# A change to a kernel

A Trainium2 kernel in raw Bass. Each change is traced through the code before it is run; then its result is given, and at the end why.

## The inputs

From the reference program:

~~~python
kernel_name = 'mk_hybrid_d1_jaxref_r8_ed8d17'
~~~

The reference program's inputs, by name, type and shape:

~~~text
L0_attn_a_hidden_states: float32 [2, 2048, 128]
L0_attn_a_Wq: float32 [1024, 128]
L0_attn_a_bq: float32 [1024]
L0_attn_a_Wk: float32 [1024, 128]
L0_attn_a_bk: float32 [1024]
L0_attn_a_Wv: float32 [1024, 128]
L0_attn_a_bv: float32 [1024]
L0_attn_a_Wo: float32 [128, 1024]
L0_attn_a_bo: float32 [128]
L0_attn_b_W: float32 [128, 384]
L0_ffn_w_router: float32 [128, 8]
L0_ffn_w1: float32 [8, 128, 512]
L0_ffn_b1: float32 [8, 512]
L0_ffn_w2: float32 [8, 512, 128]
L0_ffn_b2: float32 [8, 128]
~~~

## The kernel

This version passes the check below. Parts that the changes do not touch are left out, as marked.

~~~python
from contextlib import ExitStack
import concourse.bass as bass
from concourse import mybir
F32 = mybir.dt.float32
U32 = mybir.dt.uint32
I32 = mybir.dt.int32
F32R = mybir.dt.float32r
ALU = mybir.AluOpType
ACT = mybir.ActivationFunctionType
AX_X = mybir.AxisListType.X
P = 128
BATCH, SEQ, HID = 2, 2048, 128
TILES = BATCH * SEQ // P
SB_TILES = 4
SB = SB_TILES * P
NSB = TILES // SB_TILES
SB_PER_BATCH = NSB // BATCH
EPS = 1e-5
HEADS, HD = 16, 64
CHUNKS = HEADS * HD // P
QBUF = 4
NEG = -1e30
EXPERTS, FFN, TOPK = 8, 512, 2
STEP = 8
HCHUNKS = FFN // P
GROUP = 2 * P
GROUPS = TILES * P * TOPK // GROUP + EXPERTS
BLOCKS = TILES * P // GROUP
ROUNDS = GROUPS // STEP
XBLOCKS = (EXPERTS - 1) * BLOCKS + GROUPS
PART = 8
ZERO_DMAS = XBLOCKS // 4
ROW = HID + 2
NOWHERE = 1 << 20
MASKED = 2.0 ** 53
BTILES = SEQ // P
START = 1
class Memory:
    def __init__(self, nc, ctx):
        self.nc, self.ctx = nc, ctx
    def sb(self, name, shape, dt=F32):
        return self.ctx.enter_context(self.nc.sbuf_tensor(name, shape, dt))
    def psum(self, name, shape, dt=F32):
        return self.ctx.enter_context(self.nc.psum_tensor(name, shape, dt))
    def sem(self, name):
        return self.ctx.enter_context(self.nc.semaphore(name))
class Chain:
    def __init__(self, eng, sem):
        self.eng, self.sem, self.base, self.n = eng, sem, 0, 0
    def enter(self, start, i, per):
        self.base, self.n = start + i * per, 0
    def mark(self, ins):
        self.n += 1
        return ins.then_inc(self.sem, 1)
    def wait(self):
        self.eng.wait_ge(self.sem, START + self.base + self.n)
    def link(self, ins):
        self.mark(ins)
        self.wait()
def stand_alone(eng, s):
    eng.sem_inc(s.s_passed, 1)
NORM = "chain var std xn tp"
ROUTE = NORM + " xs xc lg sh ex both cnt slot total"
EXPERT = "t xT xl w1 w2 h gelu y yb yo"
SIGNALS = {
# ... lines 66 to 72 stand in the diff
}
def window_constants(nc, pool, s):
    nc.gpsimd.memset(s.masks[:, :, :], 0.0).then_inc(s.s_mask, 1)
    pool.wait_ge(s.s_mask, 1)
    nc.gpsimd.affine_select(out=s.masks[:, :, 0:P], in_=s.masks[:, :, 0:P], compare_op=ALU.is_ge, fill=NEG,
                            base=0, pattern=[[0, SB_PER_BATCH], [1, P]], channel_multiplier=-1)
    nc.gpsimd.affine_select(out=s.masks[:, :, P:], in_=s.masks[:, :, P:], compare_op=ALU.is_ge, fill=NEG,
                            base=0, pattern=[[0, SB_PER_BATCH], [-1, P]], channel_multiplier=1).then_inc(s.s_mask, 1)
    pool.wait_ge(s.s_mask, 2)
# ... lines 82 to 97 left out
def norm_stage(nc, sems, tag, s, first=False, router=False, collect=False):
    split = router and not s.split
    with ExitStack() as ctx:
        m = Memory(nc, ctx)
        stats = m.sb(f"stats{tag}", [P, TILES, 6])
        mean = m.sb(f"mean{tag}", [P, TILES])
        rstd = m.sb(f"rstd{tag}", [P, TILES])
        tmp = m.sb(f"tmp{tag}", [P, 6, TILES])
        tp = m.psum(f"tp{tag}", [P, 2, SB])
        S = s.signals[f"norm{tag}"]
# ... lines 108 to 113 left out
            hot, picked = (m.sb(f"{n}{tag}", [P, TOPK, TILES, EXPERTS]) for n in ("hot", "picked"))
# ... lines 115 to 118 left out
            past, skip = (m.sb(f"{n}{tag}", [P, GROUPS, EXPERTS]) for n in ("past", "skip"))
# ... lines 120 to 127 left out
        block = ctx.enter_context(nc.Block())
        SMALL = SB_TILES * EXPERTS
# ... lines 130 to 135 left out
            def _(sp):
                if collect:
                    fetch_outputs(sp, s, got)
                    return
                for to, of in s.late:
                    sp.dma_start(to, of).then_inc(s.s_late, 16)
# ... lines 142 to 164 left out
                nc.vector.tensor_scalar(tmp[:, 5, r], tmp[:, 4, r], EPS, None, ALU.add).then_inc(S["var"], 1)
# ... lines 166 to 176 left out
            def shift(i):
                r = tiles(i)
                dve.wait_ge(S["lg"], START + i + 1)
                logits = lg[:, i % 2, 0:SMALL].rearrange("p (t e) -> p t e", e=EXPERTS)
                ch.link(nc.vector.tensor_reduce(red[:, 0, r], logits, AX_X, ALU.max))
                nc.vector.tensor_tensor(sh[:, r, :], logits, red[:, 0, r].unsqueeze(2).to_broadcast(wide),
                                        ALU.subtract).then_inc(S["sh"], 1)
# ... lines 184 to 207 left out
                dve.sem_inc(S["both"], 1)
# ... lines 209 to 274 left out
                    nc.scalar.activation(tmp[:, 0, tiles(i)], tmp[:, 5, tiles(i)], ACT.Sqrt).then_inc(S["std"], 1)
# ... lines 276 to 282 left out
                                       s.xw[:, 0, tiles(i - 1), 0:HID]).then_inc(S["xc"], 1)
# ... lines 284 to 290 left out
        def _(pe):
# ... lines 292 to 294 left out
            def count(i):
                pe.wait_ge(S["both"], START + i + 1)
                if i >= 2:
                    pe.wait_ge(S["slot"], START + i - 1)
                to = cnt[:, i % 2, 0:SMALL]
                nc.tensor.matmul(to, s.before[:, :], both[:, tiles(i), :].rearrange("p t e -> p (t e)"),
                                 start=True, stop=False)
                nc.tensor.matmul(to, s.ones[:, :], acc[:, tiles(i), :].rearrange("p t e -> p (t e)"),
                                 start=False, stop=True).then_inc(S["cnt"], 1)
# ... lines 304 to 323 left out
            if router:
                pe.wait_ge(S["slot"], START + NSB - 1)
                nc.tensor.matmul(cnt[:, 0, 0:EXPERTS], s.ones[:, :], acc[:, TILES, :], start=True,
                                 stop=True).then_inc(S["total"], 1)
        if first or router:
            @block.gpsimd
            def _(pool):
                if first:
                    window_constants(nc, pool, s)
                    for n, (w, high, low) in enumerate(((s.wq, s.wqh, s.wql), (s.wk, s.wkh, s.wkl))):
                        pool.wait_ge(S["high"], START + n + 1)
# ... lines 335 to 341 stand in the diff
                        pool.wait_ge(S["xc"], START + t // SB_TILES + 1)
                        pool.wait_ge(S["slot"], START + t // SB_TILES + 1)
                    for r in range(TOPK):
                        nc.gpsimd.indirect_dma_start(
# ... lines 346 to 352 stand in the diff
        xh, xl = (m.sb(n, [P, 2, SB], F32R) for n in ("xh", "xl"))
        Q = m.sb("Q", [P, QBUF, SB])
# ... lines 355 to 364 left out
        pj = m.psum("pj", [P, SB])
        ps = m.psum("ps", [P, 2, SB])
        pt = m.psum("pt", [P, 2, 2, 2, P])
        po = m.psum("po", [P, 2, SB])
        pout = m.psum("pout", [P, SB_TILES, P])
        S = s.signals["window"]
        swap = [(w + 16) % 32 for w in range(32)]
        block = ctx.enter_context(nc.Block())
# ... lines 373 to 378 stand in the diff
        def _(pe):
            def project(high, low, c, sb):
                for n, (w, x) in enumerate(((high, xh), (high, xl), (low, xh))):
                    ins = nc.tensor.matmul(pj[:, :], w[:, c, :], x[:, bass.ds(sb % 2, 1), :].rearrange("p o t -> p (o t)"),
# ... lines 383 to 449 left out
            for t in range(SB_TILES):
                nc.tensor.matmul(pout[:, t, :], s.ones[:, :], s.ones[:, :], start=(t == 0), stop=False, skip_group_check=True)
                nc.tensor.matmul(po[:, 1, t * P:(t + 1) * P], s.ones[:, :], s.ones[:, :], start=True, stop=True)
            pe.wait_ge(S["xl"], START + 1)
            for v in range(2):
                project_q(v, v, 0, head=True)
                project_k(v, v, 0)
                if v == 0:
                    pe.wait_ge(S["xs"], START + 1)
                project_v(v, v)
# ... lines 460 to 474 stand in the diff
                                pe.wait_ge(S["xl"], START + vsb + 1)
                            project_q(v, vc, vsb)
                        if b == 1:
                            project_k(v, vc, vsb)
                        if b == 2:
                            if vc == 0:
                                pe.wait_ge(S["xs"], START + vsb + 1)
                            project_v(v, vc)
                        if b == 3:
# ... lines 484 to 489 stand in the diff
            def probabilities(c, b, G):
                act.wait_ge(S["max"], START + 2 * G + 2)
                for h in range(2):
                    nc.scalar.activation(sc[:, b, h, :], sc[:, b, h, :], ACT.Exp, scale=-1.0,
                                         bias=mx[:, b, h:h + 1],
                                         accum_out=ls[:, c % 2, b, h:h + 1]).then_inc(S["p"], 1)
            def read_pt(b, G, first=False):
                act.wait_ge(S["t"], START + G + 1)
# ... lines 498 to 513 left out
            def read_sums(u):
                act.wait_ge(S["r"], START + u + 1 + CHUNKS)
                act.wait_ge(S["norm"], START + u + 1)
                nc.scalar.copy(rT[:, :], pj[:, :]).then_inc(S["r_sb"], 1)
            act.wait_ge(s.s_small, 16 * s.n_small)
            high_x(0)
            for v in range(2):
                read_q(v, v, v0=(v == 0))
                read_k(v, v, v0=(v == 0))
# ... lines 523 to 544 stand in the diff
            def maxima(c, b, G, first=False):
                dve.wait_ge(S["s"], START + G + 1)
                if not first:
                    dve.wait_ge(S["t"], START + G - 3)
                stand_alone(dve, s)
                for h in range(2):
                    nc.vector.tensor_tensor_reduce(sc[:, b, h, :], ps[:, h, 0:2 * P],
                                                   (mask0 if b == 0 else mask)[:, :], -float(HD) ** -0.5, 3e38,
                                                   ALU.add, ALU.min, mx[:, b, h:h + 1]).then_inc(S["max"], 1)
# ... lines 554 to 570 left out
            def invert(u, c):
                dve.wait_ge(S["p"], START + 2 * SB_TILES * (u + 1))
                nc.vector.reciprocal(rs[:, c % 2, :, :], ls[:, c % 2, :, :]).then_inc(S["rs"], 1)
            def normalise(u, c):
                dve.wait_ge(S["pv"], START + SB_TILES * (u + 1))
                dve.wait_ge(S["out"], START + u + 1)
                dve.wait_ge(S["r_sb"], START + u + 1)
                nc.vector.tensor_tensor(oT[:, :], po[:, c % 2, :], rT[:, :], ALU.mult).then_inc(S["norm"], 1)
            def add_out(sb):
                dve.wait_ge(S["out"], START + CHUNKS * sb + 1)
                dve.wait_ge(S["xs"], START + sb + 1)
# ... lines 582 to 587 stand in the diff
            for v in range(2):
                swap_halves(v, 0, "q_sb", v == 0)
                times_cos(0, 0)
                swap_halves(v, 1, "k_sb", v == 0)
                times_cos(0, 1)
                keep_v(v, v)
# ... lines 594 to 601 stand in the diff
                        G = SB_TILES * u + b
                        if b == 1 and c == CHUNKS - 1:
# ... lines 604 to 609 stand in the diff
                            if c == 1:
                                add_out(sb)
                        if b == 1:
                            swap_halves(v, 0, "q_sb")
                            times_cos(vsb, 0)
                        if b == 2:
# ... lines 616 to 632 stand in the diff
            pool.sem_inc(S["k_rdy"], CHUNKS)
            def low_x(sb):
                pool.wait_ge(S["xh"], START + sb + 1)
                stand_alone(pool, s)
                half = [x[:, bass.ds(sb % 2, 1), :].rearrange("p o t -> p (o t)") for x in (xh, xl)]
                nc.gpsimd.tensor_tensor(half[1], s.xT[:, bass.ts(sb % NSB, SB)], half[0].bitcast(F32),
                                        ALU.subtract).then_inc(S["xl"], 1)
# ... lines 640 to 642 left out
                nc.gpsimd.tensor_copy(xs[:, :], s.xT[:, bass.ts(sb % NSB, SB)]).then_inc(S["xs"], 1)
            def add_bias(sb):
                own = s.padded[:, bass.ts(sb + 1, SB_TILES), :]
                nc.gpsimd.tensor_tensor(own, own, s.bo[:, :].unsqueeze(1).to_broadcast([P, SB_TILES, HID]), ALU.add)
# ... lines 647 to 665 left out
            def unit(v, c, sb, spreads=False):
# ... lines 667 to 669 left out
                nc.gpsimd.tensor_copy(K[:, c, 0:P], K[:, c, SB:]).then_inc(S["k_prev"], 1)
                pool.wait_ge(S["v_sb"], START + v + CHUNKS)
                stand_alone(pool, s)
# ... lines 673 to 675 left out
                    spread(v - 2, (c - 2) % CHUNKS)
                rotate(v, c, sb, 1)
            low_x(0)
# ... lines 679 to 695 stand in the diff
        LEAD = 5
        YBUF = 4
        xt = m.sb(f"xt{tag}", [P, STEP, GROUP // P, ROW])
        xh, xl = (m.sb(f"{n}{tag}", [P, 2, GROUP], F32R) for n in ("xh", "xl"))
        w1s = m.sb(f"w1s{tag}", [P, 2, 2, FFN], F32R)
        w2s = m.sb(f"w2s{tag}", [P, 2, HCHUNKS, P])
        hT = m.sb(f"hT{tag}", [P, 2, HCHUNKS, GROUP])
# ... lines 703 to 705 left out
        py = m.psum(f"py{tag}", [P, 2, SB])
        S = s.signals[f"experts{tag}"]
        load, put, nth = s.load, s.put, tag // 2
        xg = s.xg[nth]
        block = ctx.enter_context(nc.Block())
        def steps(eng, body, ahead=None, behind=False):
            def turn(jj):
                es = []
                if ahead is not None:
                    es = [expert(eng, STEP * jj + a) for a in range(STEP + ahead)
                          if not isinstance(jj, int) or STEP * jj + a < GROUPS]
                before = [expert(eng, STEP * jj - 1) if not isinstance(jj, int) or jj > 0 else None] if behind else []
                for k in range(STEP):
                    body(jj, k, *([es[k:]] if es else []), *([(before + es)[k]] if behind else []))
# ... lines 720 to 729 left out
        def place(eng, j):
# ... lines 731 to 737 left out
            def turn(jj):
                gs = [place(sp, STEP * jj + LEAD + a) if not outside(jj, a, LEAD) else None for a in range(STEP)]
                for k in range(STEP):
                    if not outside(jj, k, LEAD):
                        if not outside(jj, k, LEAD - STEP):
                            was = k + LEAD - STEP
                            sp.wait_ge(put[was % STEP], 32 * (nth * ROUNDS + jj + 1 + was // STEP))
                        fetch(gs[k], (k + LEAD) % STEP)
# ... lines 746 to 750 left out
            def turn(jj):
                for k in range(STEP):
                    pool.wait_ge(S["yo"], START + STEP * jj + k + 1)
                    stand_alone(pool, s)
                    for r in range(GROUP // P):
                        nc.gpsimd.indirect_dma_start(
                            out=s.yt, out_offset=bass.IndirectOffsetOnAxis(ap=xt[:, k, r, HID:HID + 1].bitcast(U32), axis=0),
                            in_=yo[:, k % YBUF, r, :], in_offset=None, bounds_check=TOPK * TILES * P - 1,
                            oob_is_err=False).then_inc(put[k], 16)
# ... lines 760 to 764 left out
            def turn(j, k, use):
                pe.wait_ge(load[k % STEP], 16 * (nth * ROUNDS + use))
                for r in range(GROUP // P):
                    ins = nc.tensor.transpose(px[:, r * P:(r + 1) * P], xt[:, k % STEP, r, 0:HID], s.ident[:, :])
                ins.then_inc(S["t"], 1)
# ... lines 770 to 802 left out
            def read(j, k):
                act.wait_ge(S["t"], START + j + 1)
                nc.scalar.copy(xh[:, k % 2, :], px[:, 0:GROUP]).then_inc(S["xT"], 1)
# ... lines 806 to 828 left out
                nc.vector.tensor_copy(w1s[:, k % 2, 1, :], s.w1[:, e, :].bitcast(F32R)).then_inc(S["w1"], 1)
# ... lines 830 to 869 left out
def full_stage(nc, sems, s):
    AHEAD = 7
    UBUF = AHEAD + 3
    with ExitStack() as ctx:
        m = Memory(nc, ctx)
        xs = m.sb("bxs", [P, SEQ])
# ... lines 876 to 878 left out
        U = m.sb("U", [P, UBUF, SB])
# ... lines 880 to 886 left out
        ps = m.psum("bps", [P, 2, SB])
        pt = m.psum("bpt", [P, 2, 4, P])
        po = m.psum("bpo", [P, 2, SB])
        S = s.signals["full"]
        block = ctx.enter_context(nc.Block())
# ... lines 892 to 926 left out
                def turn(g):
                    i, c, k0, n = chunk[g]
                    pe.wait_ge(S["p"], START + NCH * b + g + 1)
                    pe.wait_ge(S["pt"], START + NCH * b + max(g - 1, 0))
                    for t in range(n):
                        ins = nc.tensor.transpose(pt[:, g % 2, t, :], U[:, g % UBUF, t * P:(t + 1) * P], s.ident[:, :])
                    ins.then_inc(S["t"], 1)
# ... lines 934 to 970 left out
                def copy(g):
                    i, c, k0, n = chunk[g]
                    act.wait_ge(S["s"], START + NCH * b + g + 1)
                    if g >= UBUF:
                        act.wait_ge(S["t"], START + NCH * b + g - UBUF + 1)
                    nc.scalar.copy(U[:, g % UBUF, 0:n * P], ps[:, g % 2, 0:n * P]).then_inc(S["copy"], 1)
                def exponentials(g):
                    i, c, k0, n = chunk[g]
                    bias = st[:, i % UBUF, 1:2]
                    if c == 0:
                        act.wait_ge(S["bias"], START + BTILES * b + i + 1)
                        nc.scalar.activation(st[:, i % UBUF, 2:3], s.ones[:, 0:1], ACT.Exp, scale=-MASKED,
                                             bias=bias).then_inc(S["w0"], 1)
                    sl = U[:, g % UBUF, 0:n * P]
                    nc.scalar.activation(sl, sl, ACT.Exp, scale=-MASKED, bias=bias).then_inc(S["p"], 1)
                def read(g):
                    n = chunk[g][3]
                    act.wait_ge(S["t"], START + NCH * b + g + 1)
                    if g >= 2:
                        act.wait_ge(S["pv"], START + NCH * b + g - 1)
                    nc.scalar.copy(pT[:, g % 2, 0:n, :], pt[:, g % 2, 0:n, :]).then_inc(S["pt"], 1)
# ... lines 992 to 1001 left out
        def _(dve):
# ... lines 1003 to 1005 left out
            with dve.Fori(0, BATCH) as b:
                ch.enter(0, b, MARKS)
                dve.wait_ge(S["proj"], START + 12 * b)
                nc.vector.tensor_copy(xs[:, :], s.xT[:, bass.ts(b, SEQ)]).then_inc(S["xs"], 1)
# ... lines 1010 to 1033 left out
                def finish(i):
# ... lines 1035 to 1043 left out
                    if i > 0:
                        dve.wait_ge(S["w0"], START + BTILES * b + i + 1)
                        ins = nc.vector.scalar_tensor_tensor(oo[:, :], pre[:, :], st[:, i % UBUF, 2:3],
# ... lines 1047 to 1066 left out
        def _(pool):
            nc.gpsimd.memset(tri[:, :], 1.0).then_inc(S["tri"], 1)
            pool.wait_ge(S["tri"], START + 1)
            nc.gpsimd.affine_select(out=tri[:, :], in_=tri[:, :], compare_op=ALU.is_ge, fill=0.0, base=0,
                                    pattern=[[1, P]], channel_multiplier=-1).then_inc(S["tri"], 1)
# ... lines 1072 to 1074 left out
def bass_hybrid(nc, hidden, wq, wk, wv, wo, bq, bk, bv, bo, wb, w_router, w1, b1, w2, b2, cos, sin, out):
    with ExitStack() as ctx:
# ... lines 1077 to 1081 left out
        s.slot = m.sb("slot", [P, TOPK, TILES], U32)
        s.emap = m.sb("emap", [P, GROUPS], I32)
        s.gmap = m.sb("gmap", [P, GROUPS], I32)
        s.groupno = m.sb("groupno", [P, GROUPS])
        s.base = m.sb("base", [P, EXPERTS])
        s.before = m.sb("before", [P, P])
        s.xg = [nc.dram_tensor(f"xg{n}", [XBLOCKS, GROUP, ROW], F32, kind="Internal").ap() for n in range(2)]
        s.yt = nc.dram_tensor("yt", [TOPK * TILES * P, HID], F32, kind="Internal").ap()
        s.split = False
        s.b1 = m.sb("b1", [P, EXPERTS * HCHUNKS])
        s.b2 = m.sb("b2", [P, EXPERTS, HID])
        s.w_router = m.sb("w_router", [P, EXPERTS])
        s.wb = m.sb("wb", [P, 3 * HID])
        s.ident = m.sb("ident", [P, P])
        s.ones = m.sb("ones", [P, P])
        s.iota = m.sb("iota", [P, EXPERTS])
        s.bq, s.bk = (m.sb(n, [P, CHUNKS]) for n in ("bq", "bk"))
        s.s_x = [m.sem(f"s_x{i}") for i in range(NSB // 2)]
        s.s_const, s.s_small, s.s_wqkvo, s.s_rope, s.s_late, s_out = (
            m.sem(n) for n in "s_const s_small s_wqkvo s_rope s_late s_out".split())
        s.s_passed = m.sem("s_passed")
        s.load = [m.sem(f"e_load{k}") for k in range(STEP)]
        s.put = [m.sem(f"e_put{k}") for k in range(STEP)]
        s.fetched = [m.sem(f"got{i}") for i in range(NSB)]
# ... lines 1106 to 1112 stand in the diff
            s.wqh, s.wql, s.wkh, s.wkl = (a.sb(n, [P, CHUNKS, P], F32R) for n in ("wqh", "wql", "wkh", "wkl"))
            s.lin, s.rot = (a.sb(n, [P, 2, SB]) for n in ("lin", "rot"))
            s.wq, s.wk = (x[:, :, :].rearrange("p a (b c) -> p (a b) c", c=P) for x in (s.lin, s.rot))
            s.K = a.sb("K", [P, CHUNKS, P + SB])
# ... lines 1117 to 1121 left out
            s.zeros = a.sb("zeros", [P, ROW])
# ... lines 1123 to 1125 left out
            with nc.Block() as block:
                @block.sync
                def _(sp):
# ... lines 1129 to 1138 left out
                def _(pe):
                    for of_stage in s.signals.values():
                        for signal in of_stage.values():
                            pe.sem_inc(signal, START)
                @block.scalar
                def _(act):
                    for to, of in ((s.wq, wq), (s.wk, wk), (s.wv, wv), (s.wo, wo)):
                        act.dma_start(to[:, :, :], of).then_inc(s.s_wqkvo, 16)
                    for to, of in small:
                        act.dma_start(to[:, :], of).then_inc(s.s_small, 16)
                @block.gpsimd
                def _(pool):
                    nc.gpsimd.memset(s.ident[:, :], 0.0).then_inc(s.s_const, 1)
                    pool.wait_ge(s.s_const, 1)
                    nc.gpsimd.affine_select(out=s.ident[:, :], in_=s.ident[:, :], compare_op=ALU.not_equal,
                                            fill=1.0, base=0, pattern=[[-1, P]],
                                            channel_multiplier=1).then_inc(s.s_const, 1)
                    nc.gpsimd.memset(s.before[:, :], 1.0).then_inc(s.s_count, 1)
                    nc.gpsimd.iota(number[:, :], pattern=[[1, GROUPS]], base=0, channel_multiplier=0).then_inc(s.s_count, 1)
                    pool.wait_ge(s.s_count, 2)
# ... lines 1159 to 1164 stand in the diff
                    nc.vector.memset(s.zeros[:, HID:HID + 1].bitcast(U32), NOWHERE)
                    nc.vector.memset(s.zeros[:, HID + 1:], 0.0).then_inc(s.s_zero, 1)
                    nc.vector.memset(s.ones[:, :], 1.0)
                    nc.vector.memset(s.padded[:, 0:SB_TILES, :], 0.0)
                    for e in range(EXPERTS):
# ... lines 1170 to 1176 stand in the diff
                  (s.w2[:, :, :, :], w2.rearrange("e (c p) d -> p e c d", p=P))]
        s.w1h = m.sb("w1h", [P, EXPERTS, FFN], F32R)
        s.xw = m.sb("xw", [P, TOPK, TILES, ROW])
        with nc.Block() as block:
            @block.gpsimd
            def _(pool):
# ... lines 1183 to 1189 stand in the diff
        full_stage(nc, m, s)
        norm_stage(nc, m, 3, s, router=True)
        expert_stage(nc, m, 3, s)
        last_stage(nc, m, s, out, s_out)
def last_stage(nc, sems, s, out, s_out):
    with ExitStack() as ctx:
        m = Memory(nc, ctx)
        got = m.sb("got", [P, TOPK, TILES, P])
        S = s.signals["last"]
        tokens = out.rearrange("b (t p) d -> p (b t) d", p=P)
        block = ctx.enter_context(nc.Block())
        @block.vector
        def _(dve):
            ch = Chain(dve, S["chain"])
            for i in range(NSB):
                combine(nc, ch, s, got, i, 2)
                dve.sem_inc(S["sum"], 1)
        @block.sync
        def _(sp):
            fetch_outputs(sp, s, got)
            for i in range(NSB):
                sp.wait_ge(S["sum"], START + i + 1)
                r = slice(i * SB_TILES, (i + 1) * SB_TILES)
                sp.dma_start(tokens[:, r, :], s.x[:, r, :]).then_inc(s_out, 16)
            sp.wait_ge(s_out, 16 * NSB)
def kernel(**inputs):
# ... lines 1216 to 1222 left out
    rows = (_np.arange(CHUNKS)[:, None] * P + feature[None, :]).reshape(-1)
# ... lines 1224 to 1246 left out
~~~

## The check

Each version is built for the chip and then run in the instruction-level simulator with its race detector on. The run must end, and the outputs must be finite and agree with the reference within bounds. A version can fail by a data race, a semaphore race, a deadlock, NaN or inf, wrong values, a read of memory that it has not written, or a refusal by the build. The simulator fills memory that was never written with NaN and refuses most reads of bytes that still belong to an earlier tile. The race detector takes semaphore waits and drains, with what follows from them, as order. Queue order serves between TensorE's matmuls and transposes, except in the row-tile case below; on another engine it does not order a compute instruction's write after an earlier compute instruction's read, whatever the distance. It also counts as data races, when nothing orders them, two engines on one PSUM bank and 32-partition quadrant, reads included; two matmuls from different row tiles of one tiling mode into one bank and quadrant; and two Pool instructions in which different Q7 cores both read or both write the same 16 partitions, the cores being counted from each operand's start partition. A wait on an engine's compute instruction covers its earlier compute instructions. Most reads of SBUF or PSUM bytes last written under another tensor's name are refused, padding included.

## Change 1, to the kernel above

~~~diff
--- before.py
+++ after.py
@@ -66,7 +66,7 @@
     "norm0": NORM + " xT high",
     "window": "xs xh xl q_ps k_ps v_ps q_sb k_sb v_sb q_sh k_sh q_cos k_cos q_rdy k_rdy "
               "k_prev v_prev s max p t pt pv rs rb r r_sb norm out res chain pool",
-    "norm1": ROUTE + " high", "experts1": EXPERT,
+    "norm1": ROUTE + " high put", "experts1": EXPERT,
     "norm2": NORM + " xT", "full": "xs proj qk v s copy u bias p w0 t pt pv pre pre_sb o chain tri",
     "norm3": ROUTE, "experts3": EXPERT,
     "last": "chain sum",
@@ -335,7 +335,7 @@
                         nc.gpsimd.tensor_tensor(low[:, :, :], w[:, :, :], high[:, :, :].bitcast(F32),
                                                 ALU.subtract)
                     return
-                pool.wait_ge(s.s_zeroed, 16 * 2 * ZERO_DMAS)
+                pool.wait_ge(s.s_zeroed2, 16 * ZERO_DMAS)
                 rows = s.xg[tag // 2].rearrange("j p d -> (j p) d")
                 for t in range(TILES):
                     if t % SB_TILES == 0:
@@ -346,7 +346,228 @@
                             out=rows, out_offset=bass.IndirectOffsetOnAxis(ap=s.slot[:, r, t:t + 1], axis=0),
                             in_=s.xw[:, r, t, :], in_offset=None).then_inc(put, 16)
                 pool.wait_ge(put, 16 * TILES * TOPK)
-def window_stage(nc, sems, s):
+class Router:
+    LINKS = 30
+    def __init__(self, nc, m, s, tag):
+        self.nc, self.s, self.S, self.nth = nc, s, s.signals[f"norm{tag}"], tag // 2
+        small = [P, SB_TILES, EXPERTS]
+        self.stats = m.sb("r_stats", [P, SB_TILES, 6])
+        self.mean, self.rstd = (m.sb(f"r_{n}", [P, SB_TILES]) for n in ("mean", "rstd"))
+        self.tmp = m.sb("r_tmp", [P, 6, SB_TILES])
+        self.xs = m.sb("r_xs", [P, SB])
+        self.xw = m.sb("r_xw", [P, TOPK, SB_TILES, ROW])
+        self.ids = m.sb("r_ids", [P, TOPK, TILES], U32)
+        self.sh, self.ex, self.pr, self.top, self.tf, self.both, self.place = (
+            m.sb(f"r_{n}", small) for n in "sh ex pr top tf both place".split())
+        self.ti = m.sb("r_ti", small, U32)
+        self.red = m.sb("r_red", [P, 3, SB_TILES])
+        self.hot, self.picked = (m.sb(f"r_{n}", [P, TOPK, SB_TILES, EXPERTS]) for n in ("hot", "picked"))
+        self.acc = m.sb("r_acc", [P, SB_TILES + 1, EXPERTS])
+        self.slotf = m.sb("r_slotf", [P, TOPK, SB_TILES])
+        self.slot = m.sb("r_slot", [P, TOPK, SB_TILES], U32)
+    def own(self, g):
+        return self.s.x[:, bass.ts(g, SB_TILES), :]
+    def begin(self, dve, g):
+        self.ch = Chain(dve, self.S["chain"])
+        self.ch.enter(0, g, self.LINKS)
+    def link(self, ins):
+        self.ch.link(ins)
+        stand_alone(self.ch.eng, self.s)
+    def statistics(self, dve, g):
+        nc, tmp, stats = self.nc, self.tmp, self.stats
+        for t in range(SB_TILES):
+            ins = nc.vector.bn_stats(stats[:, t, :], self.s.x[:, bass.ds(g * SB_TILES + t, 1), :].rearrange("p o d -> p (o d)"))
+        self.link(ins)
+        me, mo, ve, vo = (stats[:, :, k] for k in (1, 4, 2, 5))
+        self.ch.mark(nc.vector.tensor_tensor(tmp[:, 0, :], me, mo, ALU.add))
+        self.ch.mark(nc.vector.tensor_tensor(tmp[:, 1, :], me, mo, ALU.subtract))
+        self.link(nc.vector.tensor_tensor(tmp[:, 2, :], ve, vo, ALU.add))
+        self.ch.mark(nc.vector.tensor_scalar(self.mean[:, :], tmp[:, 0, :], 0.5, None, ALU.mult))
+        self.link(nc.vector.scalar_tensor_tensor(tmp[:, 3, :], tmp[:, 1, :], 0.25, tmp[:, 1, :], ALU.mult, ALU.mult))
+        self.link(nc.vector.scalar_tensor_tensor(tmp[:, 4, :], tmp[:, 2, :], 1.0 / HID, tmp[:, 3, :], ALU.mult, ALU.add))
+        nc.vector.tensor_scalar(tmp[:, 5, :], tmp[:, 4, :], EPS, None, ALU.add).then_inc(self.S["var"], 1)
+    def root(self, act, g):
+        act.wait_ge(self.S["var"], START + g + 1)
+        self.nc.scalar.activation(self.tmp[:, 0, :], self.tmp[:, 5, :], ACT.Sqrt).then_inc(self.S["std"], 1)
+    def normalise(self, dve, g):
+        dve.wait_ge(self.S["std"], START + g + 1)
+        stand_alone(dve, self.s)
+        self.link(self.nc.vector.reciprocal(self.rstd[:, :], self.tmp[:, 0, :]))
+        dve.wait_ge(self.S["put"], START + 16 * TOPK * SB_TILES * g)
+        stand_alone(dve, self.s)
+        for t in range(SB_TILES):
+            ins = self.nc.vector.tensor_scalar(
+                self.xw[:, 0, t, 0:HID], self.s.x[:, bass.ds(g * SB_TILES + t, 1), :].rearrange("p o d -> p (o d)"),
+                self.mean[:, t:t + 1], self.rstd[:, t:t + 1], ALU.subtract, ALU.mult)
+        ins.then_inc(self.S["xn"], 1)
+    def turn(self, pe, g, tp):
+        pe.wait_ge(self.S["xn"], START + g + 1)
+        for t in range(SB_TILES):
+            ins = self.nc.tensor.transpose(tp[:, t * P:(t + 1) * P], self.xw[:, 0, t, 0:HID], self.s.ident[:, :])
+        ins.then_inc(self.S["tp"], 1)
+    def read(self, act, g, tp):
+        act.wait_ge(self.S["tp"], START + g + 1)
+        self.nc.scalar.copy(self.xs[:, :], tp).then_inc(self.S["xs"], 1)
+    def logits(self, pe, g, lg):
+        pe.wait_ge(self.S["xs"], START + g + 1)
+        for t in range(SB_TILES):
+            ins = self.nc.tensor.matmul(lg[:, t * EXPERTS:(t + 1) * EXPERTS], self.xs[:, t * P:(t + 1) * P],
+                                        self.s.w_router[:, :], start=True, stop=True)
+        ins.then_inc(self.S["lg"], 1)
+    def shift(self, dve, g, lg):
+        dve.wait_ge(self.S["lg"], START + g + 1)
+        stand_alone(dve, self.s)
+        logits = lg.rearrange("p (t e) -> p t e", e=EXPERTS)
+        self.link(self.nc.vector.tensor_reduce(self.red[:, 0, :], logits, AX_X, ALU.max))
+        self.nc.vector.tensor_tensor(self.sh[:, :, :], logits, self.red[:, 0, :].unsqueeze(2).to_broadcast(
+            [P, SB_TILES, EXPERTS]), ALU.subtract).then_inc(self.S["sh"], 1)
+    def exponentials(self, act, g):
+        act.wait_ge(self.S["sh"], START + g + 1)
+        self.nc.scalar.activation(self.ex[:, :, :], self.sh[:, :, :], ACT.Exp).then_inc(self.S["ex"], 1)
+    def order(self, dve, g):
+        nc, red, wide = self.nc, self.red, [P, SB_TILES, EXPERTS]
+        dve.wait_ge(self.S["ex"], START + g + 1)
+        stand_alone(dve, self.s)
+        self.link(nc.vector.tensor_reduce(red[:, 1, :], self.ex[:, :, :], AX_X, ALU.add))
+        self.link(nc.vector.reciprocal(red[:, 2, :], red[:, 1, :]))
+        self.link(nc.vector.tensor_tensor(self.pr[:, :, :], self.ex[:, :, :],
+                                          red[:, 2, :].unsqueeze(2).to_broadcast(wide), ALU.mult))
+        for t in range(SB_TILES):
+            ins = nc.vector.max(self.top[:, t, :], self.pr[:, t, :])
+        self.link(ins)
+    def choose(self, dve, g):
+        nc, wide, copy = self.nc, [P, SB_TILES, EXPERTS], self.nc.vector.tensor_copy
+        for t in range(SB_TILES):
+            ins = nc.vector.max_index(self.ti[:, t, :], self.top[:, t, :], self.pr[:, t, :])
+        self.ch.mark(ins)
+        for k in range(TOPK):
+            self.ch.mark(copy(self.xw[:, k, :, HID + 1], self.top[:, :, k]))
+        self.link(copy(self.xw[:, :, :, HID].bitcast(U32), self.ids[:, :, bass.ts(g, SB_TILES)]))
+        self.link(copy(self.tf[:, :, :], self.ti[:, :, :]))
+        self.ch.mark(nc.vector.tensor_tensor(self.hot[:, 0, :, :], self.s.iota[:, :].unsqueeze(1).to_broadcast(wide),
+                                             self.tf[:, :, 0:1].to_broadcast(wide), ALU.is_equal))
+        self.link(nc.vector.tensor_tensor(self.hot[:, 1, :, :], self.s.iota[:, :].unsqueeze(1).to_broadcast(wide),
+                                          self.tf[:, :, 1:2].to_broadcast(wide), ALU.is_equal))
+        self.link(nc.vector.tensor_tensor(self.both[:, :, :], self.hot[:, 0, :, :], self.hot[:, 1, :, :], ALU.add))
+    def accumulate(self, dve, g):
+        for t in range(SB_TILES):
+            self.link(self.nc.vector.tensor_tensor(self.acc[:, t + 1, :], self.acc[:, t, :], self.both[:, t, :], ALU.add))
+        dve.sem_inc(self.S["both"], 1)
+    def count(self, pe, g, cnt):
+        pe.wait_ge(self.S["both"], START + g + 1)
+        self.nc.tensor.matmul(cnt, self.s.before[:, :], self.both[:, :, :].rearrange("p t e -> p (t e)"),
+                              start=True, stop=False)
+        self.nc.tensor.matmul(cnt, self.s.ones[:, :], self.acc[:, 0:SB_TILES, :].rearrange("p t e -> p (t e)"),
+                              start=False, stop=True).then_inc(self.S["cnt"], 1)
+    def assign(self, dve, g, cnt):
+        nc, wide = self.nc, [P, SB_TILES, EXPERTS]
+        dve.wait_ge(self.S["cnt"], START + g + 1)
+        stand_alone(dve, self.s)
+        self.ch.mark(nc.vector.tensor_copy(self.acc[:, 0, :], self.acc[:, SB_TILES, :]))
+        self.link(nc.vector.tensor_tensor(self.place[:, :, :], cnt.rearrange("p (t e) -> p t e", e=EXPERTS),
+                                          self.s.base[:, :].unsqueeze(1).to_broadcast(wide), ALU.add))
+    def slots(self, dve, g):
+        nc = self.nc
+        self.ch.mark(nc.vector.tensor_tensor(self.picked[:, 0, :, :], self.hot[:, 0, :, :], self.place[:, :, :], ALU.mult))
+        self.link(nc.vector.tensor_tensor(self.picked[:, 1, :, :], self.hot[:, 1, :, :], self.place[:, :, :], ALU.mult))
+        self.link(nc.vector.tensor_reduce(self.slotf[:, :, :], self.picked[:, :, :, :], AX_X, ALU.add))
+        nc.vector.tensor_copy(self.slot[:, :, :], self.slotf[:, :, :]).then_inc(self.S["slot"], 1)
+        assert self.ch.n == self.LINKS, self.ch.n
+    def second(self, pool, g):
+        pool.wait_ge(self.S["xn"], START + g + 1)
+        stand_alone(pool, self.s)
+        self.nc.gpsimd.tensor_copy(self.xw[:, 1, :, 0:HID], self.xw[:, 0, :, 0:HID]).then_inc(self.S["xc"], 1)
+    def scatter(self, pool, g, tiles):
+        rows = self.s.xg[self.nth].rearrange("j p d -> (j p) d")
+        pool.wait_ge(self.S["xc"], START + g + 1)
+        stand_alone(pool, self.s)
+        pool.wait_ge(self.S["slot"], START + g + 1)
+        stand_alone(pool, self.s)
+        for t in tiles:
+            for r in range(TOPK):
+                self.nc.gpsimd.indirect_dma_start(
+                    out=rows, out_offset=bass.IndirectOffsetOnAxis(ap=self.slot[:, r, t:t + 1], axis=0),
+                    in_=self.xw[:, r, t, :], in_offset=None).then_inc(self.S["put"], 16)
+def tail_stage(nc, sems, s, rt):
+    with ExitStack() as ctx:
+        m = Memory(nc, ctx)
+        few = m.sb("few", [P, 7, EXPERTS])
+        fewi = m.sb("fewi", [P, 2, EXPERTS], I32)
+        past, skip = (m.sb(n, [P, GROUPS, EXPERTS]) for n in ("past", "skip"))
+        emf = m.sb("emf", [P, 3, GROUPS])
+        tp = m.psum("r_tp", [P, SB])
+        lg = m.psum("r_lg", [P, SB])
+        cnt = m.psum("r_cnt", [P, SB])
+        total = m.psum("r_total", [P, SB])
+        S = rt.S
+        g = NSB - 1
+        SMALL = SB_TILES * EXPERTS
+        block = ctx.enter_context(nc.Block())
+        @block.sync
+        def _(sp):
+            for to, of in s.late:
+                sp.dma_start(to, of).then_inc(s.s_late, 16)
+        @block.vector
+        def _(dve):
+            copy = nc.vector.tensor_copy
+            rt.begin(dve, g)
+            rt.statistics(dve, g)
+            rt.normalise(dve, g)
+            rt.shift(dve, g, lg[:, 0:SMALL])
+            rt.order(dve, g)
+            rt.choose(dve, g)
+            rt.accumulate(dve, g)
+            rt.assign(dve, g, cnt[:, 0:SMALL])
+            rt.slots(dve, g)
+            ch = Chain(dve, S["chain"])
+            ch.enter(0, NSB, rt.LINKS)
+            dve.wait_ge(S["total"], START + 1)
+            ch.link(nc.vector.tensor_scalar(fewi[:, 0, :], total[:, 0:EXPERTS], float(GROUP - 1), None, ALU.add))
+            ch.link(nc.vector.tensor_scalar(fewi[:, 1, :], fewi[:, 0, :], GROUP.bit_length() - 1, None,
+                                            ALU.logical_shift_right))
+            ch.link(copy(few[:, 0, :], fewi[:, 1, :]))
+            a, step = 0, 1
+            while step < EXPERTS:
+                ch.mark(copy(few[:, a + 1, 0:step], few[:, a, 0:step]))
+                ch.link(nc.vector.tensor_tensor(few[:, a + 1, step:], few[:, a, step:],
+                                                few[:, a, 0:EXPERTS - step], ALU.add))
+                a, step = a + 1, 2 * step
+            shape = [P, GROUPS, EXPERTS]
+            ch.mark(nc.vector.tensor_scalar(few[:, 4, :], few[:, 0, :], -1.0, float(BLOCKS), ALU.mult, ALU.add))
+            ch.link(nc.vector.tensor_tensor(past[:, :, :], s.groupno[:, :].unsqueeze(2).to_broadcast(shape),
+                                            few[:, a, :].unsqueeze(1).to_broadcast(shape), ALU.is_ge))
+            ch.mark(nc.vector.tensor_reduce(emf[:, 0, :], past[:, :, 0:EXPERTS - 1], AX_X, ALU.add))
+            ch.link(nc.vector.tensor_tensor(skip[:, :, :], past[:, :, :],
+                                            few[:, 4, :].unsqueeze(1).to_broadcast(shape), ALU.mult))
+            ch.link(nc.vector.tensor_reduce(emf[:, 1, :], skip[:, :, 0:EXPERTS - 1], AX_X, ALU.add))
+            ch.link(nc.vector.tensor_tensor(emf[:, 2, :], emf[:, 1, :], s.groupno[:, :], ALU.add))
+            ch.mark(copy(s.emap[:, :], emf[:, 0, :]))
+            ch.mark(copy(s.gmap[:, :], emf[:, 2, :]))
+            for e in range(EXPERTS):
+                dve.wait_ge(S["high"], START + e + 1)
+                nc.vector.tensor_tensor(s.w1[:, e, :].bitcast(F32R), s.w1[:, e, :], s.w1h[:, e, :].bitcast(F32),
+                                        ALU.subtract)
+        @block.scalar
+        def _(act):
+            rt.root(act, g)
+            rt.read(act, g, tp[:, :])
+            rt.exponentials(act, g)
+            act.wait_ge(s.s_late, 64)
+            for e in range(EXPERTS):
+                nc.scalar.copy(s.w1h[:, e, :], s.w1[:, e, :]).then_inc(S["high"], 1)
+        @block.tensor
+        def _(pe):
+            rt.turn(pe, g, tp[:, :])
+            rt.logits(pe, g, lg[:, 0:SMALL])
+            rt.count(pe, g, cnt[:, 0:SMALL])
+            nc.tensor.matmul(total[:, 0:EXPERTS], s.ones[:, :], rt.acc[:, SB_TILES, :], start=True,
+                             stop=True).then_inc(S["total"], 1)
+        @block.gpsimd
+        def _(pool):
+            rt.second(pool, g)
+            rt.scatter(pool, g, range(SB_TILES))
+            pool.wait_ge(S["put"], START + 16 * TOPK * TILES)
+def window_stage(nc, sems, s, rt):
     with ExitStack() as ctx:
         m = Memory(nc, ctx)
         xs = m.sb("xs", [P, SB])
@@ -373,6 +594,10 @@
         def units(sb, c):
             u = CHUNKS * sb + c
             return u, u + 2, (c + 2) % CHUNKS, (sb if c + 2 < CHUNKS else sb + 1)
+        ROOT, TURN, LOGITS, EXPS, COUNT = (2, 2), (3, 2), (4, 0), (4, 1), (6, 0)
+        few = ps[:, 0, 2 * P:2 * P + SB_TILES * EXPERTS]
+        def whole(x):
+            return x.rearrange("p a b c -> p (a b c)")
         def pos(sb):
             return bass.ts(sb % SB_PER_BATCH, SB)
         @block.tensor
@@ -460,15 +685,27 @@
             for b in range(3):
                 scores(0, b, 0, b, first=(b == 0))
             transposes(0, 0, first=True)
-            with pe.Fori(0, NSB) as sb:
+            def turn(sb, routed):
                 for c in range(CHUNKS):
                     u, v, vc, vsb = units(sb, c)
                     for b in range(SB_TILES):
                         G = SB_TILES * u + b
+                        if routed and (c, b) in (LOGITS, COUNT):
+                            for h in range(2):
+                                pe.wait_ge(S["max"], START + 2 * G + 5 + h)
+                            if (c, b) == LOGITS:
+                                rt.logits(pe, sb - 1, few)
+                            else:
+                                rt.count(pe, sb - 1, few)
                         if b == 0:
                             scores(c, 3, u, G + 3)
                         else:
                             scores((c + 1) % CHUNKS, b - 1, u + 1, G + 3)
+                        if routed and (c, b) == TURN:
+                            pe.wait_ge(S["pt"], START + G + 1)
+                            rt.turn(pe, sb - 1, whole(pt[:, b % 2, :, :, :]))
+                        if routed and (c, b - 1) == TURN:
+                            pe.wait_ge(rt.S["xs"], START + sb)
                         transposes((b + 1) % SB_TILES, G + 1)
                         if b == 0:
                             if vc == 0:
@@ -484,6 +721,9 @@
                             turn_sums(u)
                             project_out(u - 1, (c - 1) % CHUNKS, sb)
                         values(c, b, u, G)
+            turn(0, False)
+            with pe.Fori(0, NSB - 1) as i:
+                turn(i + 1, True)
             project_out(CHUNKS * NSB - 1, CHUNKS - 1, NSB - 1)
         @block.scalar
         def _(act):
@@ -523,22 +763,31 @@
             probabilities(0, 0, 0)
             probabilities(0, 1, 1)
             read_pt(0, 0, first=True)
-            with act.Fori(0, NSB) as sb:
+            def turn(sb, routed):
                 for c in range(CHUNKS):
                     u, v, vc, vsb = units(sb, c)
                     for b in range(SB_TILES):
                         G = SB_TILES * u + b
                         probabilities((c + (b + 2) // SB_TILES) % CHUNKS, (b + 2) % SB_TILES, G + 2)
+                        if routed and (c, b) == TURN:
+                            rt.read(act, sb - 1, whole(pt[:, b % 2, :, :, :]))
                         read_pt((b + 1) % SB_TILES, G + 1)
+                        if routed and (c, b) == ROOT:
+                            rt.root(act, sb - 1)
+                        if routed and (c, b) == EXPS:
+                            rt.exponentials(act, sb - 1)
                         if b == 0:
                             read_q(v, vc)
                         if b == 1:
                             read_k(v, vc)
-                        if b == 2 and c == 2:
+                        if b == 2 and c == 4:
                             act.wait_ge(S["k_ps"], START + CHUNKS * sb)
                             high_x(sb + 1)
                         if b == 3:
                             read_sums(u)
+            turn(0, False)
+            with act.Fori(0, NSB - 1) as i:
+                turn(i + 1, True)
         @block.vector
         def _(dve):
             ch = Chain(dve, S["chain"])
@@ -582,6 +831,7 @@
                 own = s.padded[:, bass.ts(sb, SB_TILES), :]
                 nc.vector.tensor_tensor(own, own, pout[:, :, :], ALU.add).then_inc(S["res"], 1)
             dve.wait_ge(s.s_rope, 64)
+            ch.link(nc.vector.memset(rt.acc[:, 0, :], 0.0))
             ch.link(nc.vector.memset(rT[:, :], 0.0))
             dve.sem_inc(S["v_sb"], CHUNKS)
             ch.link(nc.vector.tensor_copy(mask0[:, :], masks[:, 0, :]))
@@ -594,8 +844,10 @@
             for b in range(3):
                 maxima(0, b, b, first=True)
             start = ch.base + ch.n
-            with dve.Fori(0, NSB) as sb:
+            def turn(sb, routed):
                 ch.enter(start, sb, 1)
+                if routed:
+                    rt.begin(dve, sb - 1)
                 for c in range(CHUNKS):
                     u, v, vc, vsb = units(sb, c)
                     for b in range(SB_TILES):
@@ -604,6 +856,10 @@
                             ch.link(nc.vector.tensor_copy(mask0[:, :], masks[:, (sb + 1) % SB_PER_BATCH, :]))
                         if b == 2:
                             invert(u, c)
+                        if routed and (c, b) == LOGITS:
+                            rt.shift(dve, sb - 1, few)
+                        if routed and (c, b) == COUNT:
+                            rt.assign(dve, sb - 1, few)
                         maxima(c, (b + 3) % SB_TILES, G + 3)
                         if b == 0:
                             normalise(u - 1, (c - 1) % CHUNKS)
@@ -616,17 +872,35 @@
                             swap_halves(v, 1, "k_sb")
                             keep_v(v, vc)
                             times_cos(vsb, 1)
+                        if routed and (c, b) == (1, 3):
+                            dve.wait_ge(S["res"], START + sb + 1)
+                            stand_alone(dve, s)
+                            rt.statistics(dve, sb - 1)
+                        if routed and (c, b) == (3, 0):
+                            rt.normalise(dve, sb - 1)
+                        if routed and (c, b) == (4, 3):
+                            rt.order(dve, sb - 1)
+                        if routed and (c, b) == (5, 0):
+                            rt.choose(dve, sb - 1)
+                        if routed and (c, b) == (5, 3):
+                            rt.accumulate(dve, sb - 1)
+                        if routed and (c, b) == COUNT:
+                            rt.slots(dve, sb - 1)
+            turn(0, False)
+            with dve.Fori(0, NSB - 1) as i:
+                turn(i + 1, True)
             normalise(CHUNKS * NSB - 1, CHUNKS - 1)
             add_out(NSB)
         @block.sync
         def _(sp):
             sp.wait_ge(s.s_zero, 1)
-            for xg in s.xg:
+            for xg, done in zip(s.xg, (s.s_zeroed, s.s_zeroed2)):
                 part = xg.rearrange("(n j) (r p) d -> n p (j r) d", n=ZERO_DMAS, p=P)
                 for n in range(ZERO_DMAS):
                     sp.dma_start(part[n], s.zeros[:, :].unsqueeze(1).to_broadcast(
-                        [P, XBLOCKS // ZERO_DMAS * GROUP // P, ROW])).then_inc(s.s_zeroed, 16)
-            sp.wait_ge(s.s_zeroed, 16 * 2 * ZERO_DMAS)
+                        [P, XBLOCKS // ZERO_DMAS * GROUP // P, ROW])).then_inc(done, 16)
+            sp.wait_ge(s.s_zeroed, 16 * ZERO_DMAS)
+            sp.wait_ge(s.s_zeroed2, 16 * ZERO_DMAS)
         @block.gpsimd
         def _(pool):
             ch = Chain(pool, S["pool"])
@@ -679,17 +953,28 @@
             for v in range(2):
                 unit(v, v, 0)
             start = ch.base + ch.n
-            with pool.Fori(0, NSB) as sb:
+            def turn(sb, routed):
                 ch.enter(start, sb, 2 * CHUNKS)
                 for c in range(CHUNKS):
                     u, v, vc, vsb = units(sb, c)
+                    if c == 2:
+                        add_bias(sb)
                     if vc == 0:
-                        add_bias(sb)
                         pool.wait_ge(S["v_ps"], START + CHUNKS * (sb + 1))
                         take_x(sb + 1)
-                    if c == 3:
+                    if c == 5:
                         low_x(sb + 1)
                     unit(v, vc, vsb, spreads=True)
+                    if routed and c == 3:
+                        rt.second(pool, sb - 1)
+                    if routed and c == 6:
+                        pool.wait_ge(s.s_zeroed, 16 * ZERO_DMAS)
+                        rt.scatter(pool, sb - 1, (0, 1))
+                    if routed and c == 7:
+                        rt.scatter(pool, sb - 1, (2, 3))
+            turn(0, False)
+            with pool.Fori(0, NSB - 1) as i:
+                turn(i + 1, True)
 def expert_stage(nc, sems, tag, s):
     with ExitStack() as ctx:
         m = Memory(nc, ctx)
@@ -1106,7 +1391,9 @@
         s.signals = {stage: {n: m.sem(f"{stage}_{n}") for n in names.split()} for stage, names in SIGNALS.items()}
         small = [(s.bq, bq), (s.bk, bk), (s.b1, b1), (s.w_router, w_router)]
         s.n_small = len(small)
-        s.s_zero, s.s_zeroed, s.s_count, s.s_mask = (m.sem(n) for n in ("s_zero", "s_zeroed", "s_count", "s_mask"))
+        s.s_zero, s.s_zeroed, s.s_zeroed2, s.s_count, s.s_mask = (
+            m.sem(n) for n in ("s_zero", "s_zeroed", "s_zeroed2", "s_count", "s_mask"))
+        rt = Router(nc, m, s, 1)
         with ExitStack() as actx:
             a = Memory(nc, actx)
             s.wv, s.wo = (a.sb(n, [P, CHUNKS, P]) for n in ("wv", "wo"))
@@ -1159,6 +1446,9 @@
                     nc.gpsimd.affine_select(out=s.before[:, :], in_=s.before[:, :], compare_op=ALU.is_gt, fill=0.0,
                                             base=0, pattern=[[1, P]], channel_multiplier=-1)
                     nc.gpsimd.tensor_copy(s.groupno[:, :], number[:, :])
+                    for k in range(TOPK):
+                        nc.gpsimd.iota(rt.ids[:, k, :].bitcast(I32), pattern=[[P, TILES]], base=k * TILES * P,
+                                       channel_multiplier=1)
                 @block.vector
                 def _(dve):
                     nc.vector.memset(s.zeros[:, 0:HID], 0.0)
@@ -1170,7 +1460,7 @@
                         nc.vector.memset(s.iota[:, e:e + 1], float(e))
                         nc.vector.memset(s.base[:, e:e + 1], float(e * BLOCKS * GROUP))
             norm_stage(nc, m, 0, s, first=True)
-            window_stage(nc, m, s)
+            window_stage(nc, m, s, rt)
         s.w1 = m.sb("w1", [P, EXPERTS, FFN])
         s.w2 = m.sb("w2", [P, EXPERTS, HCHUNKS, HID])
         s.late = [(s.w1[:, :, :], w1.rearrange("e p f -> p e f")),
@@ -1183,7 +1473,7 @@
                 for k in range(TOPK):
                     nc.gpsimd.iota(s.xw[:, k, :, HID].bitcast(I32), pattern=[[P, TILES]], base=k * TILES * P,
                                    channel_multiplier=1)
-        norm_stage(nc, m, 1, s, router=True)
+        tail_stage(nc, m, s, rt)
         s.split = True
         expert_stage(nc, m, 1, s)
         norm_stage(nc, m, 2, s, collect=True)
~~~

### Trace

1. The hunks, in order.
- SIGNALS: `put` added to norm1.
- norm_stage: its pool wait becomes `s.s_zeroed2`, 16 * ZERO_DMAS.
- New `Router` (r_* SBUF tensors, a 30-link chain on norm1's `chain`) and `tail_stage` (four PSUM tensors, `few`, `fewi`, `past`, `skip`, `emf`).
- window_stage constants: `few = ps[:, 0, 2P:2P+32]`, and `whole` over one `pt` slot.
- PE: loop becomes `turn(0, False)` plus a Fori of NSB-1 trips with routed work (logits, count, turn).
- ACT: routed read, root and exponentials; `high_x` moves to c=4.
- DVE: memset of `rt.acc[:, 0, :]`; routed statistics, normalise, shift, order, choose, accumulate, assign, slots.
- SP: zeroing split over two semaphores.
- Pool: `add_bias` to c=2, `low_x` to c=5, `second` and `scatter` added.
- Top level: `s_zeroed2`, `rt`, iotas into `rt.ids`, calls changed, norm_stage 1 replaced by tail_stage.

2. Does LINKS = 30 hold? statistics: 1 link, 2 marks, link, mark, 2 links = 7. normalise 1 (8), shift 1 (9), order 4 (13). choose: mark, 2 marks, 2 links, mark, 2 links = 8 (21). accumulate 4 (25), assign 2 (27), slots 3 (30). The assert holds. Bases are g*30 for g = 0..6 in the loop and 7 in the tail, then NSB*30 for the totals, so the chain is continuous.

3. Are the residual rows ready for statistics? At (1,3) of trip sb the DVE waits `res` >= START+sb+1. `add_out(0..sb)` gives sb+1 increments, the last at (1,0) of that trip. For sb=1 the wait is START+2 and rows of g=0 are final. `add_bias(sb)` at c=2 touches `padded` block sb+1, which the next trip's `add_out` adds to; `take_x(sb+1)` still follows on Pool and its `xs` signal is what `add_out` awaits. Closed.

4. The `pt` loan. At (3,2), b%2 = 0. PE waits `pt` >= START+G+1, so `read_pt` of G (slot 0) is done. `rt.turn` then writes slot 0, and `transposes(3, G+1)` goes to slot 1. ACT's `rt.read` waits `tp` and copies slot 0. Before the next transposes into slot 0, at (3,3), PE executes `pe.wait_ge(rt.S["xs"], START + sb)`, which with g=sb-1 is g+1 copies. The loan is returned before reuse: closed by that wait.

5. The `ps` loan. `ps` is `[P, 2, SB]`, 512 fp32 per h, so h=0 fills exactly one 2 KiB bank. `maxima` reads `ps[:, h, 0:2 * P]`; `few` is columns 256..287 of the h=0 bank. Different columns, same bank, all 128 partitions.
At LOGITS = (4,0), trip sb=1, u=12, G=48: PE waits `max` >= START+101 then START+102, that is, both maxima of G+2=50. No DVE read of that bank is left, so the logits may be written.
PE then executes `rt.logits(pe, sb - 1, few)`, whose last matmul increments `lg`, and next `scores(c, 3, u, G + 3)`, which produces the h=0 and h=1 scores that `maxima(c, 3, 51)` reads from `ps[:, 0, 0:256]` and `ps[:, 1, 0:256]`.

6. What does DVE do at the same place? At (4,0) it runs `rt.shift(dve, sb - 1, few)`: `dve.wait_ge(self.S["lg"], START + g + 1)`, a `tensor_reduce` reading the bank of `few`, a chain wait, and a `tensor_tensor` reading it again and incrementing `sh`. Only then comes `maxima(c, 3, G + 3)`.
So after `lg` rises, DVE reads the h=0 bank twice while PE is free to write scores of G=51 into it. Is there an order from the shift to the scores?

7. The body of `scores` is among the left-out lines, so every possible ordering source is tested. A wait on `max` can ask for at most START+102: the next `max` increments come from `maxima(51)`, which waits `s` for these very scores. Between shift and `maxima(51)` the DVE issues nothing else, so a wait on any later DVE instruction would close a cycle. The shift's own signals are `chain` and `sh` of norm1, beside the `s_passed` that `stand_alone` raises; `scores` is unchanged window code, also called in the unrouted turn, and the added PE lines wait only on `max` here. ACT's consumer of `sh`, `rt.exponentials`, sits at EXPS = (4,1), and nothing between LOGITS and `scores` in the added code awaits it. The contrast with step 4 is plain: there PE waits for the reader (`xs`), here no `pe.wait_ge(rt.S["sh"], ...)` stands before the scores.

8. Do different columns excuse it? The Trainium skill's PSUM page states that two engines on one bank and 32-partition quadrant collide at any address in it, reads against a TensorE write included, and that the hardware neither stalls nor arbitrates. The check counts the same pair as a data race. The score matmuls output 128 query rows, so they share all four quadrants with the shift. The DVE reads are ordered after `logits`, but not before or after the scores. The race is met on the first routed trip, sb=1.

9. COUNT = (6,0) has the same shape. PE: `rt.count` into `few`, then `scores` of G+3. DVE: `rt.assign` waits `cnt` and reads `few` in its `tensor_tensor` add, with no PE wait for it before the scores. A second instance of the fault.

10. Remaining SBUF reuse. `xw[:, 0]` of g is read by PE's turn, Pool's copy and the DMAs; normalise(g+1) waits `put` >= START+128*(g+1), with 8 DMAs of 16 per block, and earlier waited `lg` of g, which follows the turn. `r_xs` is rewritten by ACT after exponentials(g) waited `sh`, which follows `lg`. `both` and `acc` are read by `count` and rewritten only after assign waited `cnt`. `slot` is rewritten after that same `put` wait. These close.

11. First reads. `rt.ids` is written by two iotas in the constants block, covering both k and all TILES. `acc[:, 0, :]` is zeroed before the loop; `acc[:, 1..4]` by accumulate. `xw` columns HID and HID+1 are filled in `choose` before `slot`. Scatter waits `s_zeroed` for xg[0] and norm 3 waits `s_zeroed2` for xg[1], which match the split. Closed.

12. Deadlock and resources. The DVE wait on `lg` at (4,0) needs PE's logits, which need `max` of G+2, issued by DVE at (3,3), and `xs` from ACT at (3,2): no cycle. Router adds about 9 KiB per partition; the stage total cannot be formed because several allocations are left out. The signals come to 117, and with the other semaphores the sum stays below the 256 on the core, of which some are reserved. `tail_stage` has one PSUM bank per tensor.

13. Weighing: the one firm fault is the unordered DVE read of `few` against the PE score writes in the h=0 bank of `ps`, first at LOGITS and again at COUNT. It rests on program order and does not depend on timing. The build should get through, and the forecast is that the race detector reports a PSUM bank conflict on the first routed block.

Verdict before the run: it fails with a data race (chance of passing: 6 in 100).

### Result

The version failed with a data race.

~~~text
PsumBankConflict: PSUM bank conflict (core 0): DVE READ(ps) and the earlier PE WRITE(ps) both use PSUM bank 1, partitions 0-31, and nothing orders them: the earlier instruction is PE instruction #775 and engine DVE is only synchronized with PE instructions through #774.
Prior Instruction I-1935 :  PE Matmult wait:S[window_max]>=R[PE_tmp_1932] out=[dt.float32@ps_set:[[1024, 128], [1, 256]]] in=[dt.float32@K_set+2944:[[5120, 64], [1, 256]], dt.float32@Q_set+384:[[2048, 64], [1, 128]]] start_tensor_calc=True stop_tensor_calc=True tile_size=(64, 128) tile_position=(0, 0) 
Current Instruction I-4112 : DVE TensorReduce out=[dt.float32@r_red_set:[[12, 128], [1, 4]]] in=[dt.float32@ps_set+256:[[1024, 128], [8, 4], [1, 8]]] op=AluOpType.max axis=AxisListType.X  update:S[norm1_chain]++1
~~~

## Trying a fix

Steps 5 to 7 found it: PE #775 is the h=0 score matmul of c=4, b=3 (`K_set+2944` is 4*640+384), and the DVE TensorReduce is the shift on `ps_set+256`, ordered only through #774. Step 9's COUNT gets the same mending: here PE awaits each reader.

~~~diff
--- before.py
+++ after.py
@@ -349,4 +349,5 @@
 class Router:
     LINKS = 30
+    PLACED = 27
     def __init__(self, nc, m, s, tag):
         self.nc, self.s, self.S, self.nth = nc, s, s.signals[f"norm{tag}"], tag // 2
@@ -467,4 +468,5 @@
         self.link(nc.vector.tensor_tensor(self.place[:, :, :], cnt.rearrange("p (t e) -> p t e", e=EXPERTS),
                                           self.s.base[:, :].unsqueeze(1).to_broadcast(wide), ALU.add))
+        assert self.ch.n == self.PLACED, self.ch.n
     def slots(self, dve, g):
         nc = self.nc
@@ -696,6 +698,8 @@
                             if (c, b) == LOGITS:
                                 rt.logits(pe, sb - 1, few)
+                                pe.wait_ge(rt.S["sh"], START + sb)
                             else:
                                 rt.count(pe, sb - 1, few)
+                                pe.wait_ge(rt.S["chain"], START + (sb - 1) * rt.LINKS + rt.PLACED)
                         if b == 0:
                             scores(c, 3, u, G + 3)
~~~

`sh` rises with the shift's last read, and link 27 of each 30 is the assign's add, so both loans of `few` end before the next scores. The later chain increments follow the DVE's own wait for link 27, so the PE wait races with none, and no semaphore is added. Waiting on `slot` would deadlock, since `slots` follows `maxima`. The tail's `s_late` target of 64 rests partly on left-out lines and remains the main risk. Chance of passing: 77 in 100.

The patched version stopped with an error in the simulator.

~~~text
RuntimeError: Attempt to update semaphore #189 norm1_put in software dma but it must start at 0 and instead its value is 1
~~~

### A second try, on top of the first

The `few` race no longer shows; the first try met a fault that the race had hidden. The message says `norm1_put` holds 1 where a software DMA needs 0. The change lists `put` in SIGNALS, so `pe.sem_inc(signal, START)` raises it, and `scatter` then adds 16 per DMA to it. The cure is a semaphore outside SIGNALS, one for one since the discarded draft ran out, with START dropped from its waits. In `normalise` that leaves 16 * TOPK * SB_TILES * g, which is 0 for g=0, where nothing has yet been scattered. The printed code guards such cases with `isinstance`, so the DVE's first routed trip is peeled as `turn(1, True)` and skips the wait. The tail's total becomes 16 * TOPK * TILES.

~~~diff
--- before.py
+++ after.py
@@ -67,5 +67,5 @@
     "window": "xs xh xl q_ps k_ps v_ps q_sb k_sb v_sb q_sh k_sh q_cos k_cos q_rdy k_rdy "
               "k_prev v_prev s max p t pt pv rs rb r r_sb norm out res chain pool",
-    "norm1": ROUTE + " high put", "experts1": EXPERT,
+    "norm1": ROUTE + " high", "experts1": EXPERT,
     "norm2": NORM + " xT", "full": "xs proj qk v s copy u bias p w0 t pt pv pre pre_sb o chain tri",
     "norm3": ROUTE, "experts3": EXPERT,
@@ -367,4 +367,5 @@
         self.slotf = m.sb("r_slotf", [P, TOPK, SB_TILES])
         self.slot = m.sb("r_slot", [P, TOPK, SB_TILES], U32)
+        self.put = m.sem("r_put")
     def own(self, g):
         return self.s.x[:, bass.ts(g, SB_TILES), :]
@@ -395,5 +396,6 @@
         stand_alone(dve, self.s)
         self.link(self.nc.vector.reciprocal(self.rstd[:, :], self.tmp[:, 0, :]))
-        dve.wait_ge(self.S["put"], START + 16 * TOPK * SB_TILES * g)
+        if not isinstance(g, int) or g > 0:
+            dve.wait_ge(self.put, 16 * TOPK * SB_TILES * g)
         stand_alone(dve, self.s)
         for t in range(SB_TILES):
@@ -490,5 +492,5 @@
                 self.nc.gpsimd.indirect_dma_start(
                     out=rows, out_offset=bass.IndirectOffsetOnAxis(ap=self.slot[:, r, t:t + 1], axis=0),
-                    in_=self.xw[:, r, t, :], in_offset=None).then_inc(self.S["put"], 16)
+                    in_=self.xw[:, r, t, :], in_offset=None).then_inc(self.put, 16)
 def tail_stage(nc, sems, s, rt):
     with ExitStack() as ctx:
@@ -569,5 +571,5 @@
             rt.second(pool, g)
             rt.scatter(pool, g, range(SB_TILES))
-            pool.wait_ge(S["put"], START + 16 * TOPK * TILES)
+            pool.wait_ge(rt.put, 16 * TOPK * TILES)
 def window_stage(nc, sems, s, rt):
     with ExitStack() as ctx:
@@ -892,6 +894,7 @@
                             rt.slots(dve, sb - 1)
             turn(0, False)
-            with dve.Fori(0, NSB - 1) as i:
-                turn(i + 1, True)
+            turn(1, True)
+            with dve.Fori(0, NSB - 2) as i:
+                turn(i + 2, True)
             normalise(CHUNKS * NSB - 1, CHUNKS - 1)
             add_out(NSB)
~~~

`r_put` replaces `norm1_put`, so the semaphore total stays as in the build that reached the simulator. It starts at 0 and gains 128 per block, so each DVE wait covers all earlier scatters and the tail waits for 1024. DVE still makes NSB trips: 0, 1 and six in the loop, with chain bases unchanged. New risk lies in the longer DVE stream; the unproved `s_late` target of 64 and later faults the stop hid remain. Chance of passing: 75 in 100.

The patched version passed the check.

The run confirms both orders and the zero start of `r_put`, in the simulator, as the patched version was not run on a chip. The patch cures both faults; PE gives up issuing those scores while the DVE reads `few`. The `s_late` target of 64 was met. "The printed code guards such cases with `isinstance`" goes beyond the print: the `isinstance` tests shown skip expert lookups before the first step or past the last, and the body of `outside`, which guards a wait on `put[was % STEP]`, is left out. No run shown tried the wait in `normalise` at 0, so the peel is not proven necessary.

## Why change 1 failed

Two rules decide. Two engines on one PSUM bank and quadrant need an order whatever the columns, by the PSUM page and the check. A DMA's semaphore must be 0 at its first DMA use, by the Trainium skill's DMA page; the second message reports it for a software DMA. Before the change, routing ran in a separate stage, after the window's block, and `put` stood outside SIGNALS, so its wait of 16 * TILES * TOPK had no START.

A chip is exposed to the first fault too: the page reports `PSUM_COLLISION` and wrong read data when the accesses overlap.

The trace in hindsight. The forecast was right about the first failure; steps 5 to 8 decide it.

False: step 13, "the one firm fault". Step 1 lists `put` in SIGNALS and step 10 counts from START, yet neither asks whether a software DMA's semaphore may begin at 1; the first try's run showed that it may not. Step 7, "the added PE lines wait only on `max` here": `rt.logits` also waits `xs`, though that does not order the shift. Step 12, "The signals come to 117": the failing version's list gives 7+32+16+10+6+18+14+10+2 = 115. Step 12, "about 9 KiB": the Router shapes sum to 8,496 bytes, about 8.3 KiB.

Step 9's second instance at COUNT is not named by the message, and was not run alone; the patched version guards it with a wait on `chain`. The first message shows that the score matmul, issued by left-out lines, carries a wait on `max`. Step 4 rested on the left-out `transposes`, and the pass supports its order in the simulator only.

To carry over. When spare columns of a PSUM bank are lent to another computation, check that each access to the loan is ordered against every access that another engine makes to the same bank and 32-partition quadrant, reads included, not only against the accesses to the lent columns. When a semaphore joins a list that is raised in advance, check whether a software DMA uses it, since it must be 0 at its first software DMA use.
